# A change to a kernel

A Trainium2 kernel in raw Bass. Each change is traced through the code before it is run; then its result is given, and at the end why.

## The inputs

From the reference program:

~~~python
kernel_name = 'mk_recurrent_d1_jaxref_r4_699e76'
~~~

The reference program's inputs, by name, type and shape:

~~~text
L0_attn_x: float32 [4, 512, 512]
L0_attn_wq: float32 [2048, 512]
L0_attn_wk: float32 [512, 512]
L0_attn_wv: float32 [512, 512]
L0_attn_wo: float32 [512, 2048]
L0_ffn_gate_w: float32 [512, 1536]
L0_ffn_up_w: float32 [512, 1536]
L0_ffn_down_w: float32 [1536, 512]
L0_ffn_gate_scale: float32 [1536]
L0_ffn_up_scale: float32 [1536]
L0_ffn_down_scale: float32 [512]
~~~

## The kernel

This version passes the check below. Parts that the changes do not touch are left out, as marked.

~~~python
from contextlib import ExitStack
import concourse.bass as bass
from concourse import mybir
F32 = mybir.dt.float32
F32R = mybir.dt.float32r
I32 = mybir.dt.int32
ALU = mybir.AluOpType
ACT = mybir.ActivationFunctionType
P = 128
NB, S, D = 4, 512, 512
H, HKV, DH = 16, 4, 128
FF = 1536
EPS = 1e-5
KT = D // P
TT = S // P
MT = FF // P
# ... lines 17 to 20 left out
HALF = S // 2
BLOCKS = [(2, 0, 2, 2, 2), (2, 2, 2, 2, 2), (3, 0, HG, 3, 1), (0, 0, HG, 1, 1), (1, 0, HG, 1, 1), (0, 0, HG, 0, 1)]
NBL = len(BLOCKS)
OTILES = [(slice(0, 2), slice(HALF, S)), (slice(2, 4), slice(HALF, S)),
# ... lines 25 to 39 left out
XRING = 6
ORDER = [1, 2, 3, 0]
LGROUPS = [(0, 2), (2, 4), (4, 8), (8, 12), (12, 16)]
# ... lines 43 to 47 left out
          + [(m, 0, WHOLE) for m in range(SLABS, MT)])
NPIECES = len(PIECES)
UNITS = [(s, m) for m in range(MT) for s in (0, 1)] + [(s, m) for s in (2, 3) for m in range(MT)]
NU = len(UNITS)
UNIT = {sm: u for u, sm in enumerate(UNITS)}
TRING = 3
QK = 1 + HG
VT_AT = {(2, m): 2 * TT + m for m in range(TT)} | {(3, m): 3 * TT + m for m in range(TT)}
NV = NB * TT
# ... lines 57 to 63 stand in the diff
for x, t in enumerate((1, 3, 5, 7, 9, 11, 13, 15)):
    for half in range(2):
        VD_AT[2 + (t + half) // MT, (t + half) % MT] = (x, half)
AW_FROM = 6
EXP_MASK = 0x7F800000
F8_SCALE = 1.5 * 2.0**20
F8_FLOOR = 1.5 * 2.0**14
def attention_mlp_kernel(nc, x_nat, x_t, attn_w, wv_tab, out_w, mlp_w, scales, rope_tab, decay_tab, q_decay_tab,
                         k_decay_tab, ident_in, out):
    ctx = ExitStack()
    with ctx:
        sem = lambda name: ctx.enter_context(nc.semaphore(name))
        def sb(name, shape, dt=F32, scope=ctx):
            return scope.enter_context(nc.sbuf_tensor(name, shape, dt))
# ... lines 78 to 83 stand in the diff
        tail = ExitStack()
        tail_sb = sb("tail_sb", [P, 2, KT, S], scope=tail)
        tail.close()
        xn0 = sb("xn0", [P, 2, KT, S], F32R)
        early = ExitStack()
        wst = sb("wst", [P, WRING, WHOLE], scope=early)
        mag = sb("mag", [P, WHOLE], scope=early)
        fz0 = sb("fz0", [P, 2, S], scope=early)
        early_end = nc.sbuf_base
# ... lines 93 to 95 left out
        vd_split = sb("vd_split", [P, 2, 2, S], F32R, scope=middle)
        v_raw = sb("v_raw", [P, 2, NG, DH], scope=middle)
        vd_sb = sb("vd_sb", [P, 2, S], scope=middle)
# ... lines 99 to 101 left out
        rope = sb("rope", [P, 2, S])
        stage_all = sb("stage", [P, 2 * KT, KT * P])
        stage = stage_all[:, 2 * KT - XRING:, :]
        assert nc.sbuf_base >= early_end + XRING * KT * P * 4
        mlp = ExitStack()
        xn12 = sb("xn12", [P, 2, 2, KT, S], F32R, scope=mlp)
# ... lines 108 to 111 left out
        f_all = sb("f_all", [P, MT, S], scope=mlp)
        fsplit = sb("fsplit", [P, FRING, 2, S], F32R, scope=mlp)
        gout = sb("gout", [P, KT, S], scope=mlp)
        scale_sb = sb("scale_sb", [P, 2 * MT + KT], scope=mlp)
        stats = sb("stats", [P, NB * TT, 6], scope=mlp)
        mv = sb("mv", [P, NB * TT, 2], scope=mlp)
        rs = sb("rs", [P, 4, NB * TT], scope=mlp)
        minus_half = sb("minus_half", [P, TT], scope=mlp)
        floor_b = sb("floor_b", [P, 1], scope=mlp)
# ... lines 121 to 126 stand in the diff
        rot2 = sb("rot2", [P, RRING, S])
        q_r = sb("q_r", [P, 2, HG, S], F32R)
        k_r = sb("k_r", [P, 2, S], F32R)
        kn_r = sb("kn_r", [P, 2, VD, DH], F32R)
        v_r = sb("v_r", [P, 2, TT, DH], F32R)
        vd_r = sb("vd_r", [P, VD, 2, S], F32R)
        d_sb = sb("d_sb", [P, SRING, S])
        d_r = sb("d_r", [P, SRING, 2, S], F32R)
        decay = sb("decay", [P, HG, 2, P])
# ... lines 136 to 139 left out
        o_r = sb("o_r", [P, 2, HG, S], F32R)
        acc = sb("acc", [P, NB, KT, S])
        fin = stage_all[:].rearrange("p (u t) s -> p u t s", t=2)
        bank = [ctx.enter_context(nc.psum_tensor(f"bank{i}", [P, 512], F32)) for i in range(8)]
        down_ps = bank[0:4]
        gu_ps = bank[4:7]
        sc_ps = bank[0:3]
        o_ps = [bank[3], bank[6], bank[7], bank[3]]
        inter_ps = o_ps[0:2]
        proj_ps = [bank[4], bank[5], bank[0], bank[1], bank[2]]
        out_ps = [bank[4], bank[6], bank[5], bank[4]]
        def st_bank(n):
            return bank[7] if is_first(n) else bank[3]
        tail_ps = [bank[5], bank[0], bank[4], bank[1], bank[2], bank[6]]
        TAIL = [(0, slice(HALF, S)), (1, slice(HALF, S)), (2, slice(0, S)), (3, slice(0, S)), (0, slice(0, HALF)), (1, slice(0, HALF))]
        def tail_in(u):
            return tail_sb[:, :, u, :]
        def proj_bank(n, tile):
            return ([bank[4], bank[5], bank[6], bank[4], bank[5]] if is_first(n) else proj_ps)[tile]
        kt_ps = bank[7]
        def v_bank(v):
            return bank[4 + v] if v < TT else bank[v - TT] if v < 2 * TT else bank[7]
        def v_slot(v):
            return v_first[v % VFIRST // 2][:, v % 2] if v < 2 * TT else vs[:, v % VSLOT]
        def v_ring(v):
            return (v % VFIRST, v // VFIRST) if v < 2 * TT else (VFIRST + v % VSLOT, (v - 2 * TT) // VSLOT)
        def xn_of(s):
            return xn12[:, s - 1] if s in (1, 2) else xn0[:]
        x_in = [sem(f"x_in{i}") for i in range(XRING)]
        w_first = [sem(f"w_first{i}") for i in range(SLABS * PARTS)]
        w_in = [sem(f"w_in{i}") for i in range(WRING)]
        const_in = sem("const_in"); ident_sem = sem("ident_sem"); rope_in = sem("rope_in")
        decay_in = sem("decay_in"); k_decay_in = sem("k_decay_in"); xn_in = sem("xn_in")
        aw_in = sem("aw_in"); ow_in = sem("ow_in"); gate_out = sem("gate_out"); xn_out = sem("xn_out"); xn_out0 = sem("xn_out0")
        fin_ld = [sem(f"fin_ld{u}") for u in range(KT)]
        stored = [sem(f"stored{u}") for u in range(KT)]
# ... lines 176 to 181 stand in the diff
        down_d = sem("down_d"); gate_d = sem("gate_d")
        aw_hi = sem("aw_hi"); aw_lo = sem("aw_lo"); ow_hi = sem("ow_hi"); ow_lo = sem("ow_lo")
        proj_d = sem("proj_d"); turned = sem("turned"); rot_d = sem("rot_d"); qk_sum = sem("qk_sum")
        qk_hi = sem("qk_hi"); qk_lo = sem("qk_lo")
        wv_in = [sem(f"wv_in{k}") for k in range(KT)]; wv_hi = sem("wv_hi"); wv_lo = sem("wv_lo")
        v_d = sem("v_d"); v_hi = sem("v_hi"); v_lo = sem("v_lo")
        v_out = [sem(f"v_out{i}") for i in range(VFIRST + VSLOT)]; v_back = [sem(f"v_back{i}") for i in range(VSLOT)]
        raw_d = sem("raw_d"); vd_m = sem("vd_m"); vd_hi = sem("vd_hi"); vd_lo = sem("vd_lo")
        vd_out = [sem("vd_out0"), sem("vd_out1")]
        v_in = sem("v_in"); vd_in = sem("vd_in"); state_d = sem("state_d")
        kt_d = sem("kt_d"); kn_hi = sem("kn_hi"); kn_lo = sem("kn_lo")
        score_d = sem("score_d"); decayed = sem("decayed"); q_decayed = sem("q_decayed")
        d_hi = sem("d_hi"); d_lo = sem("d_lo"); d_used = sem("d_used"); st_hi = sem("st_hi"); st_lo = sem("st_lo")
        o_hi = sem("o_hi"); o_lo = sem("o_lo"); out_d = sem("out_d"); acc_d = sem("acc_d")
        fin_p = sem("fin_p"); fin_d = sem("fin_d")
# ... lines 197 to 203 stand in the diff
            return PARTS * SLABS + 2 * (m - SLABS) + (2 if down else 1)
        def slot(e):
            return (e + VD) % SRING
        def prior(n, e):
            return n * NEL + (e - SRING + 1 if e >= SRING else e + SRING - NEL + 1 if e < NEL - SRING else e - NEL + 1)
        def run_steps(eng, step):
            def group(g, final):
                step(g * NB, g, 0, start=True, final=final)
                with eng.Fori(1, NB - 1) as b:
                    step(b + g * NB, g, b, final=final)
                step(g * NB + (NB - 1), g, NB - 1, edge=not final, final=final, last=final)
            group(0, False)
            with eng.Fori(1, NG - 1) as g:
                group(g, False)
            group(NG - 1, True)
# ... lines 219 to 227 stand in the diff
            def load_w(m):
                if m >= WRING:
                    sp.wait_ge(w_ready, ready(m - WRING, down=True))
                sp.dma_start(wst[:, m % WRING, :], mlp_w[m]).then_inc(w_in[m % WRING], 16)
            def spill_xn(s):
                sp.wait_ge(ln_lo, TT * (s + 1))
                sp.dma_start(xn_dram[ORDER[s]], xn_of(s).bitcast(F32)).then_inc(xn_out0 if s == 0 else xn_out, 16)
            def spill_last(i):
                a, k = i // 2, i % 2 * 2
                sp.wait_ge(ln_lo, NB * TT)
                sp.dma_start(xn_dram[ORDER[NB - 1], :, a, k:k + 2, :], xn0[:, a, k:k + 2, :].bitcast(F32)).then_inc(xn_out, 16)
            def store_gates(s):
                for d in range(KT):
                    sp.wait_ge(gate_d, s * KT + d + 1)
                    sp.dma_start(g_dram[d, :, bass.ts(ORDER[s], S)], gout[:, d, :]).then_inc(gate_out, 16)
# ... lines 243 to 245 left out
            def load_aw(g):
                sp.dma_start(stage[:, 0:PT, :], attn_w[g]).then_inc(aw_in, 16)
            def store_v(v):
                s, j = divmod(v, TT)
                sp.wait_ge(v_lo, v + 1)
                for part in range(2):
                    sp.dma_start(v_dram[ORDER[s], :, :, part, j, :].rearrange("g p e -> p g e"),
                                 v_slot(v)[:, part]).then_inc(v_out[v_ring(v)[0]], 16)
            def fetch_v(x):
                s, j = DECAY_JOBS[x]
                r = REFETCH[x]
                if x == 2:
                    for i in range(VFIRST):
                        sp.wait_ge(v_out[i], 32 * (2 * TT // VFIRST))
                sp.wait_ge(v_out[VFIRST + r], 32 * (TT // VSLOT))
                if x >= 4:
                    sp.wait_ge(raw_d, x - 1)
                for part in range(2):
                    sp.dma_start(vs[:, r, part], v_dram[ORDER[s], :, :, part, j, :].rearrange("g p e -> p g e")).then_inc(v_back[r], 16)
            def store_vd(x, half):
                s, j = DECAY_JOBS[x]
                for g in (2 * half, 2 * half + 1):
                    y = NG * x + g
                    sp.wait_ge(vd_lo, y + 1)
                    sp.dma_start(vd_dram[ORDER[s], g, :, j], vd_split[:, y % 2].bitcast(F32)).then_inc(vd_out[y % 2], 16)
# ... lines 271 to 287 left out
            load_w(3)
            for v in range(TT + 1, 2 * TT):
                store_v(v)
            load_w(4)
            spill_xn(0)
            for i in range(2 * TT, 3 * TT):
                load_x(i)
            load_w(5)
# ... lines 296 to 301 stand in the diff
            for s in (2, 3):
                store_gates(s - 2)
                for m in range(MT):
                    if (s, m) in VT_AT:
# ... lines 306 to 317 stand in the diff
                        sp.dma_start(rope[:], rope_tab).then_inc(rope_in, 16)
            sp.wait_ge(aw_lo, PT)
            sp.dma_start(stage[:, 0:HG, :], out_w[0]).then_inc(ow_in, 16)
            sp.wait_ge(xn_out, 16 * (NB - 2 + SPILL))
            sp.wait_ge(xn_out0, 16)
            for r in range(VSLOT):
                sp.wait_ge(v_out[VFIRST + r], 32 * (2 * TT // VSLOT))
                sp.wait_ge(vd_out[r], 16 * (NG * len(DECAY_JOBS) // 2))
            sp.wait_ge(gu_done, 2 * NU)
# ... lines 327 to 338 left out
            def load_fin(b, u):
                if b >= 1:
                    sp.wait_ge(stored[u], 16 * b)
                sp.dma_start(fin[:, u, 0, :], x_t[u, :, bass.ts(b, S)]).then_inc(fin_ld[u], 16)
                sp.dma_start(fin[:, u, 1, :], g_dram[u, :, bass.ts(b, S)]).then_inc(fin_ld[u], 16)
            def store_fin(b, u):
                sp.wait_ge(fin_d, b * KT + u + 1)
                sp.dma_start(out[u, :, bass.ts(b, S)], fin[:, u, 0, :]).then_inc(stored[u], 16)
            def group(g, final):
                for b in range(NB):
# ... lines 349 to 352 left out
                    if final and b == 0:
                        sp.wait_ge(gate_out, 16 * KT * NB)
# ... lines 355 to 364 left out
                    if b == NB - 1 and not final:
                        sp.wait_ge(aw_lo, g * PT + 2 * PT)
                        sp.dma_start(stage[:, 0:HG, :], out_w[g + 1]).then_inc(ow_in, 16)
# ... lines 368 to 385 left out
            def load_tail(u):
                tokens = slice((NB - 1) * S, NB * S)
                if u == 0:
                    sp.wait_ge(proj_d, NG * NB * PT)
                sp.dma_start(tail_in(u)[:, 0, :], x_t[u, :, tokens]).then_inc(tail_ld[u], 16)
                sp.dma_start(tail_in(u)[:, 1, :], g_dram[u, :, tokens]).then_inc(tail_ld[u], 16)
            def last_stores():
                for k, (u, cols) in enumerate(TAIL):
# ... lines 394 to 396 left out
                    sp.dma_start(out[u, :, (NB - 1) * S + cols.start:(NB - 1) * S + cols.stop],
# ... lines 398 to 405 left out
                sp.wait_ge(stored[u], 16 * (NB - 1))
            sp.wait_ge(tail_stored, 16 * len(TAIL))
        @block.scalar
        def _(act):
            def norm(i):
                act.wait_ge(rstd_d, i // TT + 2)
                act.activation(stage[:, i % XRING, :], stage[:, i % XRING, :], ACT.Identity,
                               bias=nmr[:, i:i + 1], scale=rstd[:, i:i + 1]).then_inc(normed, 1)
# ... lines 414 to 423 stand in the diff
                act.activation(mag[:, c0:c1], mag[:, c0:c1], ACT.Relu, bias=floor_b[:],
                               scale=F8_SCALE).then_inc(k_made, 1)
            def silu_gate(s, m):
                u = UNIT[s, m]
                act.wait_ge(gu_done, 2 * u + 1)
                if s == 0 and m >= 2:
                    act.wait_ge(f_lo, m - 1)
                elif s >= 2:
                    act.wait_ge(f_lo, (s - 1) * MT + m + 1)
                if s == 1 and m in (KT, KT + 2):
                    act.wait_ge(v_out[2 + (m - KT) // 2], 32 * (2 * TT // VFIRST))
                dst = fz0[:, m % 2, :] if s == 0 else f_all[:, m, :]
                act.activation(dst, gu_ps[(2 * u) % 3][:], ACT.Silu, scale=scale_sb[:, m:m + 1]).then_inc(silu_d, 1)
            def fuse_hi(e):
                s, m = divmod(e, MT)
                act.wait_ge(f_d, UNIT[s, m] + 1)
# ... lines 440 to 442 left out
                act.copy(fsplit[:, e % FRING, 0, :], src).then_inc(f_hi, 1)
            def gates(s):
                act.wait_ge(down_d, s * MT + MT)
                if s >= 1:
                    act.wait_ge(gate_out, s * (16 * KT))
                for d in range(KT):
                    act.activation(gout[:, d, :], down_ps[d][:], ACT.Silu,
                                   scale=scale_sb[:, 2 * MT + d:2 * MT + d + 1]).then_inc(gate_d, 1)
            def aw_split_hi(g, t):
                act.wait_ge(aw_in, g * 16 + 16)
                act.copy(aw[:, 0, t, :, :], stage[:, t, :]).then_inc(aw_hi, 1)
            def wv_split_hi(k):
                act.wait_ge(wv_in[k], 16)
                act.copy(wv[:, 0, k, :], wv_raw[:, k, :]).then_inc(wv_hi, 1)
            def v_round(v):
                act.wait_ge(v_d, v + 1)
                r, use = v_ring(v)
                if use >= 1:
                    act.wait_ge(v_out[r], 32 * use)
                if v == 2 * TT:
                    act.wait_ge(w_ready, ready(MT - 1, down=True))
                elif v in (2 * TT + 2, 2 * TT + 3):
                    act.wait_ge(raw_d, v - 2 * TT - 1)
                elif v >= 3 * TT:
                    act.wait_ge(raw_d, v - 3 * TT + 5)
                act.copy(v_slot(v)[:, 0].bitcast(F32R), v_bank(v)[:].rearrange("p (g e) -> p g e", g=NG)).then_inc(v_hi, 1)
            def vd_round(x, half):
                for g in (2 * half, 2 * half + 1):
# ... lines 471 to 474 left out
                    act.copy(vd_split[:, y % 2, 0, :], vd_sb[:, y % 2, :]).then_inc(vd_hi, 1)
# ... lines 476 to 478 left out
            norm_hi(0)
            wv_split_hi(KT - 1)
            for i in range(1, TT):
                norm_hi(i)
# ... lines 483 to 487 left out
            for i in range(TT, 2 * TT):
                norm(i)
# ... lines 490 to 492 left out
            for i in range(TT, 2 * TT):
                norm_hi(i)
# ... lines 495 to 500 left out
            w_floor(5)
            v_round(TT + 2)
            w_floor(6)
            v_round(TT + 3)
            silu_gate(1, 0)
            for m in range(1, MT):
                silu_gate(0, m)
                fuse_hi(m)
# ... lines 509 to 519 stand in the diff
            for s in (2, 3):
                for m in range(MT):
                    if m == 0:
                        gates(s - 2)
                    fuse_hi((s - 1) * MT + m + 1)
                    silu_gate(s, m)
                    if (s, m) in VD_AT:
# ... lines 527 to 537 stand in the diff
                                act.wait_ge(vd_out[r], 16 * (NG * len(DECAY_JOBS) // 2))
                            for r in range(VSLOT):
                                act.wait_ge(v_out[VFIRST + r], 32 * (2 * TT // VSLOT))
                        aw_split_hi(0, m - AW_FROM)
            def ow_split_hi(g, h):
                act.wait_ge(ow_in, g * 16 + 16)
                if h == 0:
                    act.wait_ge(out_d, g * (NB * KT) + KT)
                act.copy(ow[:, 0, h, :], stage[:, h, :]).then_inc(ow_hi, 1)
            def qk_round(n, r):
# ... lines 548 to 552 left out
                act.copy(dst, rot1[:, r % RRING, :]).then_inc(qk_hi, 1)
            def turn(n, r):
# ... lines 555 to 559 left out
                elif r == 0 and not first:
                    act.wait_ge(qk_sum, n * QK)
                act.copy(rot2[0:ROT, r % RRING, :], ps[ROT:, :])
                act.copy(rot2[ROT:, r % RRING, :], ps[0:ROT, :]).then_inc(turned, 1)
            def kn_round(n):
                act.wait_ge(kt_d, n + 1)
                act.copy(kn_r[:, 0, :, :], kt_ps[:, 0:HALF].rearrange("p (t e) -> p t e", t=VD)).then_inc(kn_hi, 1)
            def st_round(n):
                act.wait_ge(state_d, n + 1)
                act.copy(st_r[:, 0, :, :], st_bank(n)[:].rearrange("p (h e) -> p h e", h=HG)).then_inc(st_hi, 1)
            def decayed_round(n, e):
# ... lines 571 to 578 left out
                act.copy(d_r[:, slot(e), 0, :], d_sb[:, slot(e), :]).then_inc(d_hi, 1)
# ... lines 580 to 600 left out
            def o_round(n, i):
# ... lines 602 to 605 left out
                act.copy(o_r[:, 0, hs, qs], o_ps[i][:].rearrange("p (h c) -> p h c", h=hs.stop - hs.start)).then_inc(o_hi, 1)
            def step(n, g, b, start=False, edge=False, final=False, last=False):
# ... lines 608 to 615 left out
                elif not last:
# ... lines 617 to 625 left out
                if edge:
                    beside = {r: [lambda t=t: aw_split_hi(g + 1, t) for t in ts] for r, ts in ((0, (3, 4)),)}
# ... lines 628 to 637 left out
            projections(0, {1: [lambda: fuse_hi(first + 3)], -1: [lambda: fuse_hi(first + 4)],
                            2: [lambda: fuse_hi(first + 5)],
                            3: [lambda: fuse_hi(first + 6), lambda: fuse_hi(first + 7)],
                            4: [lambda: fuse_hi(first + 8), lambda: fuse_hi(first + 9)],
                            QK: [lambda: fuse_hi(first + 10), lambda: fuse_hi(first + 11)],
                            "state": [lambda: gates(NB - 1)]})
            for t in range(1, HEAD):
                decayed_round(0, SC + t)
            run_steps(act, step)
# ... lines 647 to 654 stand in the diff
                for i in range(i0, i1):
                    dve.bn_aggr(mv[:, i, :], stats[:, i, :]).then_inc(aggr_d, 1)
                dve.wait_ge(aggr_d, i1)
                dve.tensor_scalar(rs[:, 0, i0:i1], mv[:, i0:i1, 1], EPS, None, ALU.add).then_inc(var_d, 1)
            def inv_std(grp):
                i0, i1 = LGROUPS[grp]
                c = 3 * grp
                guess = rs[:, 1, i0:i1]
                dve.wait_ge(pow_d, grp + 1)
                dve.tensor_tensor(rs[:, 2, i0:i1], guess, rs[:, 0, i0:i1], ALU.mult).then_inc(newton, 1)
                dve.wait_ge(newton, c + 1)
                dve.scalar_tensor_tensor(out=rs[:, 3, i0:i1], in0=rs[:, 2, i0:i1], scalar=-0.5, in1=guess,
                                         op0=ALU.mult, op1=ALU.mult).then_inc(newton, 1)
                dve.wait_ge(newton, c + 2)
                dve.scalar_tensor_tensor(out=rstd[:, i0:i1], in0=rs[:, 3, i0:i1], scalar=1.5, in1=guess,
                                         op0=ALU.add, op1=ALU.mult).then_inc(newton, 1)
                dve.wait_ge(newton, c + 3)
                dve.scalar_tensor_tensor(out=nmr[:, i0:i1], in0=mv[:, i0:i1, 0], scalar=-1.0, in1=rstd[:, i0:i1],
                                         op0=ALU.mult, op1=ALU.mult).then_inc(rstd_d, 1)
            def norm(i):
                dve.wait_ge(rstd_d, 1 if i < LGROUPS[0][1] else 2)
                dve.tensor_scalar(stage[:, i % XRING, :], stage[:, i % XRING, :], rstd[:, i:i + 1], nmr[:, i:i + 1],
                                  ALU.mult, ALU.add).then_inc(normed, 1)
            def norm_lo(i):
                s, j = divmod(i, TT)
# ... lines 680 to 685 stand in the diff
                if m < SLABS:
                    dve.wait_ge(w_first[q], 16)
                else:
                    dve.wait_ge(w_in[m % WRING], 16 * ((m - SLABS) // WRING + 1))
                if m >= SLABS:
                    dve.wait_ge(w_ready, ready(m - 1, down=True))
                elif m == 1:
                    dve.wait_ge(w_ready, ready(0, down=True) if c0 >= GU else c0 // (KT * P) + 1)
                dve.tensor_scalar(mag[:, c0:c1].bitcast(I32), wst[:, m % WRING, c0:c1].bitcast(I32),
                                  EXP_MASK, None, ALU.bitwise_and).then_inc(k_exp, 1)
            def w_round(q):
                m, c0, c1 = PIECES[q]
                dve.wait_ge(k_made, q + 1)
                dve.scalar_tensor_tensor(out=wst[:, m % WRING, c0:c1], in0=mag[:, c0:c1], scalar=F8_FLOOR,
                                         in1=wst[:, m % WRING, c0:c1], op0=ALU.add, op1=ALU.subtract).then_inc(k_neg, 1)
                dve.wait_ge(k_neg, q + 1)
                if c0 < GU:
                    top = min(c1, GU)
                    dve.scalar_tensor_tensor(out=gu_w[:, m].rearrange("p a k c -> p (a k c)")[:, c0:top],
                                             in0=mag[:, c0:top], scalar=F8_FLOOR, in1=wst[:, m % WRING, c0:top],
                                             op0=ALU.add, op1=ALU.subtract).then_inc(w_ready, 1)
                if c1 > GU:
                    dve.scalar_tensor_tensor(out=dn_w[:, m].rearrange("p k c -> p (k c)"), in0=mag[:, GU:c1], scalar=F8_FLOOR,
                                             in1=wst[:, m % WRING, GU:c1], op0=ALU.add, op1=ALU.subtract).then_inc(w_ready, 1)
            def fuse(s, m):
                u = UNIT[s, m]
                f = fz0[:, m % 2, :] if s == 0 else f_all[:, m, :]
                dve.wait_ge(gu_done, 2 * u + 2)
                dve.wait_ge(silu_d, u + 1)
                dve.scalar_tensor_tensor(out=f, in0=gu_ps[(2 * u + 1) % 3][:], scalar=scale_sb[:, MT + m:MT + m + 1],
                                         in1=f, op0=ALU.mult, op1=ALU.mult).then_inc(f_d, 1)
            def wv_split_lo(k):
                dve.wait_ge(wv_hi, k + 1)
                dve.tensor_tensor(wv[:, 1, k, :], wv_raw[:, k, :], wv[:, 0, k, :].bitcast(F32), ALU.subtract).then_inc(wv_lo, 1)
            def v_rest(v):
                dve.wait_ge(v_hi, v + 1)
                dve.tensor_tensor(v_slot(v)[:, 1].bitcast(F32R), v_bank(v)[:].rearrange("p (g e) -> p g e", g=NG),
                                  v_slot(v)[:, 0], ALU.subtract).then_inc(v_lo, 1)
            def vd_mult(x, half):
                s, j = DECAY_JOBS[x]
                if half == 0:
                    if x in REFETCH:
                        dve.wait_ge(v_back[x % VSLOT], 32 if x in (2, 3) else 64)
                    else:
                        dve.wait_ge(v_lo, s * TT + j + 1)
                    dve.tensor_tensor(v_raw[:, x % 2], vs[:, x % VSLOT, 0], vs[:, x % VSLOT, 1], ALU.add).then_inc(raw_d, 1)
                dve.wait_ge(raw_d, x + 1)
                for g in (2 * half, 2 * half + 1):
# ... lines 734 to 736 left out
                    dve.tensor_tensor(vd_sb[:, g % 2, :].rearrange("p (h e) -> p h e", h=HG),
                                      v_raw[:, x % 2, g, :].unsqueeze(1).broadcast_to([P, HG, DH]),
                                      k_decay[:, g, j, :].unsqueeze(2).broadcast_to([P, HG, DH]), ALU.mult).then_inc(vd_m, 1)
            def vd_rest(x, half):
                for g in (2 * half, 2 * half + 1):
                    y = NG * x + g
                    dve.wait_ge(vd_hi, y + 1)
                    dve.tensor_tensor(vd_split[:, y % 2, 1, :], vd_sb[:, y % 2, :], vd_split[:, y % 2, 0, :].bitcast(F32),
                                      ALU.subtract).then_inc(vd_lo, 1)
            def aw_split_lo(g, t):
                dve.wait_ge(aw_hi, g * PT + t + 1)
                dve.tensor_tensor(aw[:, 1, t, :, :],
                                  stage[:, t, :].rearrange("p (k c) -> p k c", k=KT),
                                  aw[:, 0, t, :, :].bitcast(F32), ALU.subtract).then_inc(aw_lo, 1)
# ... lines 751 to 757 left out
            norm(0)
            norm(1)
            inv_std(1)
            norm(2)
            norm(3)
            wv_split_lo(0)
            wv_split_lo(1)
            norm_lo(0)
            wv_split_lo(2)
            wv_split_lo(3)
            for i in range(1, TT):
                norm_lo(i)
# ... lines 770 to 786 left out
            for i in range(TT, 2 * TT):
                norm_lo(i)
# ... lines 789 to 800 left out
            for m in range(1, MT):
                if m + 1 < MT:
                    w_round(PARTS * SLABS + m + 1 - SLABS)
                fuse(0, m)
                if m + 2 < MT:
                    w_exponent(PARTS * SLABS + m + 2 - SLABS)
                if m in (4, 5):
                    tile_stats(2 * TT + 2 * (m - 4))
                    tile_stats(2 * TT + 2 * (m - 4) + 1)
                if m == 5:
# ... lines 811 to 819 stand in the diff
                    if s == 2 and m < 2:
                        tile_stats(3 * TT + 2 * m)
                        tile_stats(3 * TT + 2 * m + 1)
                    if s == 2 and m == 1:
                        mean_var(4)
                    if s == 2 and m == 2:
                        inv_std(4)
                    if (s, m) in VD_AT:
                        vd_mult(*VD_AT[s, m])
                    fuse(s, m)
                    if (s, m) in VD_AT:
# ... lines 831 to 838 stand in the diff
                dve.wait_ge(ow_hi, g * HG + h + 1)
                dve.tensor_tensor(ow[:, 1, h, :], stage[:, h, :], ow[:, 0, h, :].bitcast(F32),
                                  ALU.subtract).then_inc(ow_lo, 1)
            dve.wait_ge(rope_in, 16)
            def rotate(n, r):
                first = is_first(n)
                dve.wait_ge(turned, n * QK + r + 1)
                if r >= RRING:
# ... lines 847 to 851 left out
                elif r == 0 and not first:
                    dve.wait_ge(qk_lo, n * QK)
                    dve.wait_ge(q_decayed, n * HG)
                dve.tensor_tensor(rot1[:, r % RRING, :], proj_bank(n, r)[:], rope[:, 0, :], ALU.mult)
                dve.tensor_tensor(rot2[:, r % RRING, :], rot2[:, r % RRING, :], rope[:, 1, :],
                                  ALU.mult).then_inc(rot_d, 1)
            def qk_rest(n, r):
                dve.wait_ge(qk_hi, n * QK + r + 1)
                dst, hi = (k_r[:, 1, :], k_r[:, 0, :]) if r == 0 else (q_r[:, 1, r - 1, :], q_r[:, 0, r - 1, :])
                dve.tensor_tensor(dst, rot1[:, r % RRING, :], hi.bitcast(F32), ALU.subtract).then_inc(qk_lo, 1)
            def q_decay_head(n, h):
# ... lines 863 to 865 left out
                dve.tensor_tensor(d_sb[:, slot(e), bass.ts(h % 2, HALF)], rot1[:, (h + 1) % RRING, HALF:S],
                                  q_decay[:, h, :], ALU.mult).then_inc(q_decayed, 1)
            def kn_rest(n):
                dve.wait_ge(kn_hi, n + 1)
                dve.tensor_tensor(kn_r[:, 1, :, :], kt_ps[:, 0:HALF].rearrange("p (t e) -> p t e", t=VD),
                                  kn_r[:, 0, :, :].bitcast(F32), ALU.subtract).then_inc(kn_lo, 1)
            def st_rest(n):
                dve.wait_ge(st_hi, n + 1)
                dve.tensor_tensor(st_r[:, 1, :, :], st_bank(n)[:].rearrange("p (h e) -> p h e", h=HG),
                                  st_r[:, 0, :, :].bitcast(F32), ALU.subtract).then_inc(st_lo, 1)
# ... lines 876 to 894 left out
            def decay_block(n, t):
                j, h0, nh, i0, ni = BLOCKS[t]
# ... lines 897 to 903 left out
                dve.tensor_tensor(by_head(d_sb[:, slot(e), :]), by_head(sc_ps[t % TRING][:]),
                                  decay[:, h0:h0 + nh, i0 - j:i0 - j + ni, :], ALU.mult).then_inc(decayed, 1)
            def o_rest(n, i):
                dve.wait_ge(o_hi, n * NOT + i + 1)
                hs, qs = OTILES[i]
                dve.tensor_tensor(o_r[:, 1, hs, qs], o_ps[i][:].rearrange("p (h c) -> p h c", h=hs.stop - hs.start),
                                  o_r[:, 0, hs, qs].bitcast(F32), ALU.subtract).then_inc(o_lo, 1)
# ... lines 911 to 916 left out
            def finish(n, b, u):
                dve.wait_ge(acc_d, n * KT + KT + u + 1)
                dve.wait_ge(fin_ld[u], b * 32 + 32)
                dve.tensor_tensor(fin[:, u, 1, :], acc[:, b, u, :], fin[:, u, 1, :], ALU.mult).then_inc(fin_p, 1)
                dve.wait_ge(fin_p, b * KT + u + 1)
                dve.tensor_tensor(fin[:, u, 0, :], fin[:, u, 1, :], fin[:, u, 0, :], ALU.add).then_inc(fin_d, 1)
            def tail_piece(k):
# ... lines 924 to 931 left out
                dve.tensor_tensor(gate, acc[:, b, u, cols], gate, ALU.mult).then_inc(tail_p, 1)
                dve.wait_ge(tail_p, k + 1)
                dve.tensor_tensor(x, gate, x, ALU.add).then_inc(tail_d, 1)
            def step(n, g, b, start=False, edge=False, final=False, last=False):
# ... lines 936 to 947 left out
                elif not last:
# ... lines 949 to 962 left out
                if edge:
                    beside = {r: [lambda t=t: aw_split_lo(g + 1, t) for t in ts] for r, ts in ((0, (3, 4)),)}
# ... lines 965 to 983 left out
        def _(pool):
# ... lines 985 to 987 left out
            def power(grp):
                i0, i1 = LGROUPS[grp]
                pool.wait_ge(var_d, grp + 1)
                pool.tensor_tensor(rs[:, 1, i0:i1], rs[:, 0, i0:i1], minus_half[:, 0:i1 - i0], ALU.pow).then_inc(pow_d, 1)
            def fuse_rest(e):
# ... lines 993 to 995 left out
                pool.tensor_tensor(fsplit[:, e % FRING, 1, :], src, fsplit[:, e % FRING, 0, :].bitcast(F32),
                                   ALU.subtract).then_inc(f_lo, 1)
# ... lines 998 to 1010 left out
            def decayed_rest(n, e):
                pool.wait_ge(d_hi, n * NEL + e + 1)
                pool.tensor_tensor(d_r[:, slot(e), 1, :], d_sb[:, slot(e), :],
                                   d_r[:, slot(e), 0, :].bitcast(F32), ALU.subtract).then_inc(d_lo, 1)
# ... lines 1015 to 1025 left out
            def finish(n, b, u):
                pool.wait_ge(acc_d, n * KT + KT + u + 1)
                pool.wait_ge(fin_ld[u], b * 32 + 32)
                pool.tensor_tensor(fin[:, u, 1, :], acc[:, b, u, :], fin[:, u, 1, :], ALU.mult).then_inc(fin_p, 1)
# ... lines 1030 to 1052 left out
        def _(pe):
# ... lines 1054 to 1058 left out
            def v_part(v, parts):
                s, j = divmod(v, TT)
                for x in parts:
                    a, c = SPLIT[x]
                    last = products(v_bank(v)[:], [(xn_of(s)[:, a, k, bass.ts(j, P)], wv[:, c, k, :]) for k in range(KT)],
                                    start=x == 0, stop=x == len(SPLIT) - 1)
                return last
            def v_first_high(v):
                pe.wait_ge(ln_hi, v + 1)
                if v == 0:
                    pe.wait_ge(wv_hi, KT)
                v_part(v, (0,))
            def v_first_rest(v):
                if v == 0:
                    pe.wait_ge(wv_lo, KT)
                pe.wait_ge(ln_lo, v + 1)
                v_part(v, (1, 2)).then_inc(v_d, 1)
            def v_tile(v):
                if v < 2 * TT:
# ... lines 1078 to 1083 stand in the diff
            def ln_transpose(i):
# ... lines 1085 to 1094 stand in the diff
            def free_bank(q):
                if q >= 3:
                    pe.wait_ge(f_d if (q - 3) % 2 else silu_d, (q - 3) // 2 + 1)
                else:
                    pe.wait_ge(v_lo, q + 1)
            def gate_up_half(u, side, part):
                s, m = UNITS[u]
                return products(gu_ps[(2 * u + side) % 3][:], [(gu_w[:, m, side, k, :], xn_of(s)[:, part, k, :]) for k in range(KT)],
                                start=(part == 0), stop=(part == 1))
            def gate_up(u):
                s, m = UNITS[u]
                for side in range(2):
                    if s == 0:
                        pe.wait_ge(w_ready, 2 * m + side + 1 if m < SLABS else ready(m))
                    elif m == 0:
                        pe.wait_ge(ln_lo, TT * (s + 1))
# ... lines 1111 to 1113 left out
                    last.then_inc(gu_done, 1)
            def down(e):
# ... lines 1116 to 1119 left out
                if e == 0:
                    pe.wait_ge(v_lo, 2 * TT)
                elif m == 0:
# ... lines 1123 to 1128 left out
            ln_transpose(0)
            ln_transpose(1)
            v_first_high(0)
            ln_transpose(2)
            v_first_high(1)
            ln_transpose(3)
            v_first_high(2)
            v_first_high(3)
            for v in range(TT):
                v_first_rest(v)
            gate_up(UNIT[0, 0])
            for i in range(TT, 2 * TT):
                ln_transpose(i)
            for v in range(TT, 2 * TT):
                v_tile(v)
            gate_up(UNIT[1, 0])
# ... lines 1145 to 1152 stand in the diff
                down(m)
            for s in (2, 3):
                for m in range(MT):
# ... lines 1156 to 1163 stand in the diff
                if g_edge is not None:
                    pe.wait_ge(aw_lo, g_edge * PT + tile + 1)
                if tile == 0 and not first:
                    pe.wait_ge(xn_in, n * 16)
                if first and tile == 0:
                    pe.wait_ge(f_d, NU - 1)
                elif first and tile == 1:
                    pe.wait_ge(silu_d, NU)
                elif first and tile == 2:
                    pe.wait_ge(f_d, NU)
                elif first:
                    pe.wait_ge(rot_d, tile - 2)
                elif tile == 0:
                    pe.wait_ge(rot_d, n * QK)
                    pe.wait_ge(acc_d, n * KT)
                elif tile >= 2:
# ... lines 1180 to 1182 left out
            def transpose_k(n):
# ... lines 1184 to 1186 left out
                else:
                    pe.wait_ge(v_lo, NV)
                for j in range(VD):
                    last = pe.transpose(kt_ps[:, bass.ts(j, P)], rot1[:, 0, bass.ts(j, P)], ident[:])
# ... lines 1191 to 1199 left out
            def inter(n):
# ... lines 1201 to 1205 left out
                for x in range(QD):
                    pe.wait_ge(d_lo, n * NEL + x + 1)
                    tile = inter_ps[x][:].rearrange("p (h c) -> p h c", h=2)
                    for h in range(2):
                        last = products(tile[:, h, :], [(st_r[:, a, 2 * x + h, :], d_r[:, slot(x), c, bass.ts(h, HALF)])
# ... lines 1211 to 1219 left out
            def scores(n, t):
                j, h0, nh, i0, ni = BLOCKS[t]
# ... lines 1222 to 1227 left out
                products(sc_ps[t % TRING][:], [(k_r[:, a, bass.ts(j, P)], q_r[:, c, h0:h0 + nh, i0 * P:(i0 + ni) * P])
                                               for a, c in SPLIT]).then_inc(score_d, 1)
            def times_v(n, t):
                j, h0, nh, i0, ni = BLOCKS[t]
# ... lines 1232 to 1243 left out
                else:
                    x = OF_BLOCK[t]
                    products(o_ps[x][:], pairs(slice(0, S)), start=t in (3, 5), stop=t in ODONE).then_inc(d_used, 1)
            def last_out_projection(n):
                pe.wait_ge(acc_d, n * KT + KT)
                for k, (u, cols) in enumerate(TAIL):
                    if k == 0:
                        pe.wait_ge(o_lo, n * NOT + 2)
                    elif k == 2:
                        pe.wait_ge(o_lo, n * NOT + NOT)
                    products(tail_ps[k][:, 0:cols.stop - cols.start], [(ow[:, a, h, bass.ts(u, P)], o_r[:, c, h, cols])
                                                                       for h in range(HG) for a, c in SPLIT]).then_inc(tail_out, 1)
            def out_projection(n, g, u):
                if u == 0:
                    pe.wait_ge(rot_d, n * QK + QK + 1)
                elif u == 2:
                    pe.wait_ge(rot_d, n * QK + QK + 2)
                elif u == KT - 1:
                    pe.wait_ge(acc_d, n * KT + KT + 1)
                products(out_ps[u][:], [(ow[:, a, h, bass.ts(u, P)], o_r[:, c, h, :])
# ... lines 1264 to 1314 left out
def _constants():
# ... lines 1316 to 1318 left out
    angle = (np.arange(S, dtype=f)[:, None] * inv[None, :]).astype(f).T.astype(np.float64)
# ... lines 1320 to 1327 left out
    q_decay = np.broadcast_to(q_decay, (NG, P, HG, HALF)).astype(f)
    k_decay = np.exp(-lam[:, None] * np.arange(HALF - 1, -1, -1)).reshape(NG, HG, VD, P).transpose(3, 0, 2, 1).astype(f)
    c = np.ascontiguousarray
    return rope, c(decay), c(q_decay), c(k_decay), np.eye(P, dtype=f)
def kernel(L0_attn_x, L0_attn_wq, L0_attn_wk, L0_attn_wv, L0_attn_wo, L0_ffn_gate_w, L0_ffn_up_w, L0_ffn_down_w,
# ... lines 1333 to 1338 left out
    x_nat = c(x.reshape(NB, TT, P, D).transpose(0, 2, 1, 3))
    x_t = c(x.reshape(NB * S, KT, P).transpose(1, 2, 0))
# ... lines 1341 to 1351 left out
    arrays = {"x_nat": x_nat, "x_t": x_t, "attn_w": attn_w, "wv_tab": wv_tab, "out_w": out_w, "mlp_w": mlp_w, "scales": scales,
              "rope": rope, "decay": decay, "q_decay": q_decay, "k_decay": k_decay, "ident": ident}
    nc = bacc.Bacc("TRN2", target_bir_lowering=False, num_devices=1, dynamic_dma_scratch_size=1024)
    args = [nc.dram_tensor(f"in_{k}", a.shape, F32, kind="ExternalInput").ap() for k, a in arrays.items()]
    out = nc.dram_tensor("out_t", (KT, P, NB * S), F32, kind="ExternalOutput").ap()
# ... lines 1357 to 1359 left out
    return got.reshape(D, NB, S).transpose(1, 2, 0)
~~~

## The check

Each version is built for the chip and then run in the instruction-level simulator with its race detector on. The run must end, and the outputs must be finite and agree with the reference within bounds. A version can fail by a data race, a semaphore race, a deadlock, NaN or inf, wrong values, a read of memory that it has not written, or a refusal by the build. The simulator fills memory that was never written with NaN and refuses most reads of bytes that still belong to an earlier tile. The race detector takes semaphore waits and drains, with what follows from them, as order. Queue order serves between TensorE's matmuls and transposes, except in the row-tile case below; on another engine it does not order a compute instruction's write after an earlier compute instruction's read, whatever the distance. It also counts as data races, when nothing orders them, two engines on one PSUM bank and 32-partition quadrant, reads included; two matmuls from different row tiles of one tiling mode into one bank and quadrant; and two Pool instructions in which different Q7 cores both read or both write the same 16 partitions, the cores being counted from each operand's start partition. A wait on an engine's compute instruction covers its earlier compute instructions. Most reads of SBUF or PSUM bytes last written under another tensor's name are refused, padding included.

## Change 1, to the kernel above

~~~diff
--- before.py
+++ after.py
@@ -57,7 +57,8 @@
 VSLOT = 2
 VFIRST = 4
 SPILL = 4
-LND = 4
+NAT = [i % XRING for i in range(3 * TT)] + [4, 5, 0, 1]
+TURNED = {2: [0, 1, 2, 3], 3: [2, 3, 4, 5]}
 DECAY_JOBS = [(2, 0), (2, 1), (0, 0), (0, 1), (1, 0), (1, 1), (3, 0), (3, 1)]
 REFETCH = {2: 0, 3: 1, 4: 0, 5: 1}
 VD_AT = {}
@@ -78,6 +79,7 @@
         v_dram = nc.dram_tensor("v_split", (NB, NG, P, 2, TT, DH), F32, kind="Internal").ap()
         vd_dram = nc.dram_tensor("v_decayed", (NB, NG, P, VD, 2, S), F32, kind="Internal").ap()
         xn_dram = nc.dram_tensor("xn_split", (NB, P, 2, KT, S), F32, kind="Internal").ap()
+        row_dram = nc.dram_tensor("ln_rows", (2, 2, TT, P), F32, kind="Internal").ap()
         g_dram = nc.dram_tensor("mlp_gate", (KT, P, NB * S), F32, kind="Internal").ap()
         ident = sb("ident", [P, P])
         k_decay = sb("k_decay", [P, NG, VD, HG])
@@ -121,6 +123,7 @@
         rstd = sb("rstd", [P, NB * TT], scope=mlp)
         nmr = sb("nmr", [P, NB * TT], scope=mlp)
         mlp.close()
+        rows = gout[:, 0:2, :]
         wv_raw = f_all[:, MT - KT:MT, :]
         v_first = [t.rearrange("p (r a) (g e) -> p r a g e", r=2, g=NG) for t in (gout[:], f_all[:, KT:2 * KT, :])]
         rot1 = sb("rot1", [P, RRING, S])
@@ -176,6 +179,7 @@
         tail_ld = [sem(f"tail_ld{u}") for u in range(KT)]; tail_stored = sem("tail_stored")
         stats_d = sem("stats_d"); aggr_d = sem("aggr_d"); var_d = sem("var_d"); pow_c = sem("pow_c"); pow_d = sem("pow_d")
         floor_c = sem("floor_c"); newton = sem("newton"); rstd_d = sem("rstd_d")
+        row_out = sem("row_out"); row_in = sem("row_in"); xt_in = [sem(f"xt_in{k}") for k in range(KT)]; centred = sem("centred"); scaled = sem("scaled")
         normed = sem("normed"); ln_t = sem("ln_t"); ln_hi = sem("ln_hi"); ln_lo = sem("ln_lo")
         k_exp = sem("k_exp"); k_made = sem("k_made"); k_neg = sem("k_neg"); w_ready = sem("w_ready")
         gu_done = sem("gu_done"); silu_d = sem("silu_d"); f_d = sem("f_d"); f_hi = sem("f_hi"); f_lo = sem("f_lo")
@@ -197,7 +201,7 @@
         tail_out = sem("tail_out"); tail_acc = sem("tail_acc"); tail_p = sem("tail_p"); tail_d = sem("tail_d")
         block = ctx.enter_context(nc.Block())
         def ln_ps(i):
-            return bank[i % TT] if i < 2 * TT else bank[7]
+            return bank[i % TT]
         def ready(m, down=False):
             if m < SLABS:
                 return 2 * SLABS + m + 1 if down else 2 * m + 2
@@ -219,9 +223,33 @@
         @block.sync
         def _(sp):
             def load_x(i):
-                if i >= XRING:
+                if i >= 3 * TT + 2:
+                    sp.wait_ge(ln_lo, 2 * TT + NAT[i] + 1)
+                elif i >= 3 * TT:
+                    sp.wait_ge(stats_d, i - 1)
+                elif i >= XRING:
                     sp.wait_ge(ln_t, i - XRING + 1)
-                sp.dma_start(stage[:, i % XRING, :], x_nat[ORDER[i // TT], :, i % TT, :]).then_inc(x_in[i % XRING], 16)
+                sp.dma_start(stage[:, NAT[i], :], x_nat[ORDER[i // TT], :, i % TT, :]).then_inc(x_in[NAT[i]], 16)
+            def load_rows(s):
+                sp.wait_ge(rstd_d, s + 2)
+                i0, i1 = s * TT, s * TT + TT
+                sp.dma_start(row_dram[s - 2, 0].rearrange("t p -> p t"), mv[:, i0:i1, 0], allow_slow_non_contiguous=True).then_inc(row_out, 16)
+                sp.dma_start(row_dram[s - 2, 1].rearrange("t p -> p t"), rstd[:, i0:i1], allow_slow_non_contiguous=True).then_inc(row_out, 16)
+                for k in range(KT):
+                    if s == 2:
+                        sp.wait_ge(ln_t if k < 2 else stats_d, 2 * TT if k < 2 else 2 * TT + k - 1)
+                    else:
+                        sp.wait_ge(ln_lo if k < 2 else stats_d, 2 * TT + k + 3 if k < 2 else 3 * TT + k - 1)
+                    sp.dma_start(stage[:, TURNED[s][k], :], x_t[k, :, bass.ts(ORDER[s], S)]).then_inc(xt_in[k], 16)
+                if s == 2:
+                    for r in range(2):
+                        sp.wait_ge(v_out[r], 32 * (2 * TT // VFIRST))
+                else:
+                    sp.wait_ge(gate_out, 16 * KT)
+                sp.wait_ge(row_out, 32 * (s - 1))
+                for r in range(2):
+                    row = row_dram[s - 2, r].rearrange("t p -> (t p)")
+                    sp.dma_start(rows[:, r, :], row.unsqueeze(0).broadcast_to([P, S])).then_inc(row_in, 16)
             def load_piece(q):
                 m, c0, c1 = PIECES[q]
                 sp.dma_start(wst[:, m, c0:c1], mlp_w[m, :, c0:c1]).then_inc(w_first[q], 16)
@@ -296,6 +324,7 @@
             spill_xn(1)
             for m in range(6, MT):
                 load_w(m)
+            load_rows(2)
             for i in range(3 * TT, 4 * TT):
                 load_x(i)
             spill_xn(2)
@@ -306,12 +335,14 @@
                         store_v(VT_AT[s, m])
                     if (s, m) in VD_AT:
                         store_vd(*VD_AT[s, m])
+                    if s == 2 and m == 2:
+                        load_rows(3)
                     if s == 2 and m in (3, 5, 7, 9):
                         fetch_v((m + 1) // 2)
                     if s == 2 and m >= MT - SPILL:
                         spill_last(m - (MT - SPILL))
                     if (s, m) == (2, MT - SPILL):
-                        sp.wait_ge(ln_t, NB * TT)
+                        sp.wait_ge(ln_lo, NB * TT)
                         sp.dma_start(stage[:, 0:PT, :], attn_w[0]).then_inc(aw_in, 16)
                     if (s, m) == (3, TT):
                         sp.wait_ge(vd_lo, NG * len(DECAY_JOBS))
@@ -414,10 +445,14 @@
             def norm_hi(i):
                 s, j = divmod(i, TT)
                 act.wait_ge(ln_t, i + 1)
-                if i == 3 * TT:
-                    act.wait_ge(xn_out0, 16)
                 act.copy(xn_of(s)[:, 0, :, bass.ts(j, P)],
                          ln_ps(i)[:].rearrange("p (k c) -> p k c", k=KT)).then_inc(ln_hi, 1)
+            def norm_t_hi(s, k):
+                act.wait_ge(scaled, (s - 2) * KT + k + 1)
+                if s == 3 and k == 0:
+                    act.wait_ge(xn_out0, 16)
+                    act.wait_ge(gu_done, 2 * UNIT[1, MT - 1] + 2)
+                act.copy(xn_of(s)[:, 0, k, :], stage[:, TURNED[s][k], :]).then_inc(ln_hi, 1)
             def w_floor(q):
                 m, c0, c1 = PIECES[q]
                 act.wait_ge(k_exp, q + 1)
@@ -509,11 +544,9 @@
                 silu_gate(1, m)
                 if m + 2 < MT:
                     w_floor(PARTS * SLABS + m + 2 - SLABS)
-                if m in (6, 7):
-                    norm(2 * TT + 2 * (m - 6))
-                    norm(2 * TT + 2 * (m - 6) + 1)
-                if 7 <= m < 7 + TT:
-                    norm_hi(2 * TT + m - 7)
+                if m in (MT - 2, MT - 1):
+                    norm_t_hi(2, 2 * (m - MT + 2))
+                    norm_t_hi(2, 2 * (m - MT + 2) + 1)
             fuse_hi(MT)
             for r in range(2):
                 act.wait_ge(v_out[r], 32 * (2 * TT // VFIRST))
@@ -527,11 +560,9 @@
                         vd_round(*VD_AT[s, m])
                     if (s, m) in VT_AT:
                         v_round(VT_AT[s, m])
-                    if s == 2 and m in (2, 3):
-                        norm(3 * TT + 2 * (m - 2))
-                        norm(3 * TT + 2 * (m - 2) + 1)
-                    if s == 2 and LND <= m < LND + TT:
-                        norm_hi(3 * TT + m - LND)
+                    if s == 2 and m in (5, 6):
+                        norm_t_hi(3, 2 * (m - 5))
+                        norm_t_hi(3, 2 * (m - 5) + 1)
                     if s == 3 and AW_FROM <= m < AW_FROM + PT:
                         if m == AW_FROM:
                             for r in range(2):
@@ -647,8 +678,8 @@
         @block.vector
         def _(dve):
             def tile_stats(i):
-                dve.wait_ge(x_in[i % XRING], 16 * (i // XRING + 1))
-                dve.bn_stats(stats[:, i, :], stage[:, i % XRING, :]).then_inc(stats_d, 1)
+                dve.wait_ge(x_in[NAT[i]], 16 * (NAT[:i].count(NAT[i]) + 1))
+                dve.bn_stats(stats[:, i, :], stage[:, NAT[i], :]).then_inc(stats_d, 1)
             def mean_var(grp):
                 i0, i1 = LGROUPS[grp]
                 dve.wait_ge(stats_d, i1)
@@ -680,6 +711,21 @@
                 dve.wait_ge(ln_hi, i + 1)
                 hi, lo = (xn_of(s)[:, part, :, bass.ts(j, P)] for part in range(2))
                 dve.tensor_tensor(lo, ln_ps(i)[:].rearrange("p (k c) -> p k c", k=KT), hi.bitcast(F32),
+                                  ALU.subtract).then_inc(ln_lo, 1)
+            def norm_t(s, ks):
+                dve.wait_ge(row_in, 32 * (s - 1))
+                c = (s - 2) * KT
+                for k in ks:
+                    dve.wait_ge(xt_in[k], 16 * (s - 1))
+                    xt = stage[:, TURNED[s][k], :]
+                    dve.tensor_tensor(xt, xt, rows[:, 0, :], ALU.subtract).then_inc(centred, 1)
+                for k in ks:
+                    dve.wait_ge(centred, c + k + 1)
+                    xt = stage[:, TURNED[s][k], :]
+                    dve.tensor_tensor(xt, xt, rows[:, 1, :], ALU.mult).then_inc(scaled, 1)
+            def norm_t_lo(s, k):
+                dve.wait_ge(ln_hi, s * TT + k + 1)
+                dve.tensor_tensor(xn_of(s)[:, 1, k, :], stage[:, TURNED[s][k], :], xn_of(s)[:, 0, k, :].bitcast(F32),
                                   ALU.subtract).then_inc(ln_lo, 1)
             def w_exponent(q):
                 m, c0, c1 = PIECES[q]
@@ -811,9 +857,14 @@
                     mean_var(3)
                 if m == 6:
                     inv_std(3)
-                if 7 <= m < 7 + TT:
-                    norm_lo(2 * TT + m - 7)
+                if m in (MT - 2, MT - 1):
+                    norm_t(2, (2 * (m - MT + 2), 2 * (m - MT + 2) + 1))
+                if m == MT - 1:
+                    norm_t_lo(2, 0)
+                    norm_t_lo(2, 1)
                 fuse(1, m)
+            norm_t_lo(2, 2)
+            norm_t_lo(2, 3)
             dve.wait_ge(k_decay_in, 16)
             for s in (2, 3):
                 for m in range(MT):
@@ -831,8 +882,11 @@
                         vd_rest(*VD_AT[s, m])
                     if (s, m) in VT_AT:
                         v_rest(VT_AT[s, m])
-                    if s == 2 and LND <= m < LND + TT:
-                        norm_lo(3 * TT + m - LND)
+                    if s == 2 and m in (5, 6):
+                        norm_t(3, (2 * (m - 5), 2 * (m - 5) + 1))
+                    if s == 2 and m in (6, 7):
+                        norm_t_lo(3, 2 * (m - 6))
+                        norm_t_lo(3, 2 * (m - 6) + 1)
                     if s == 3 and AW_FROM <= m < AW_FROM + PT:
                         aw_split_lo(0, m - AW_FROM)
             def ow_split_lo(g, h):
@@ -1078,6 +1132,7 @@
                     pe.wait_ge(ln_lo, v + 1)
                 elif v in (2 * TT, 3 * TT):
                     pe.wait_ge(ln_lo, v + TT)
+                    pe.wait_ge(v_lo, v)
                 else:
                     pe.wait_ge(v_lo, v)
                 v_part(v, range(len(SPLIT))).then_inc(v_d, 1)
@@ -1085,10 +1140,6 @@
                 pe.wait_ge(normed, i + 1)
                 if TT <= i < 2 * TT:
                     pe.wait_ge(ln_lo, i - TT + 1)
-                elif i in (2 * TT, 3 * TT):
-                    pe.wait_ge(v_lo, i)
-                elif i > 2 * TT:
-                    pe.wait_ge(ln_lo, i)
                 for k in range(KT):
                     last = pe.transpose(ln_ps(i)[:, bass.ts(k, P)], stage[:, i % XRING, bass.ts(k, P)], ident[:])
                 last.then_inc(ln_t, 1)
@@ -1145,8 +1196,6 @@
             for m in range(1, MT):
                 gate_up(UNIT[0, m])
                 gate_up(UNIT[1, m])
-                if 7 <= m < 7 + TT:
-                    ln_transpose(2 * TT + m - 7)
                 if m >= FLAG:
                     down(m - FLAG)
             for m in range(MT - FLAG, MT):
@@ -1156,8 +1205,6 @@
                     gate_up(UNIT[s, m])
                     if (s, m) in VT_AT:
                         v_tile(VT_AT[s, m])
-                    if s == 2 and LND <= m < LND + TT:
-                        ln_transpose(3 * TT + m - LND)
                     down((s - 1) * MT + m)
             def project(n, tile, g_edge=None):
                 first = is_first(n)
~~~

### Trace

1. The diff, in order.
- NAT maps tiles 0..11 to slots i%6 and tiles 12..15 to 4, 5, 0, 1. TURNED gives slots 0-3 for s=2 and 2-5 for s=3.
- `row_dram` is new in DRAM, and `rows` is a view of `gout[:, 0:2, :]`.
- Semaphores `row_out`, `row_in`, `xt_in[4]`, `centred` and `scaled` are new.
- `ln_ps` no longer uses bank 7.
- SP: `load_x` gets new waits, `load_rows` is new and called for s=2 and s=3, and the attn_w load waits on `ln_lo`.
- ACT: `norm_t_hi` replaces `norm`/`norm_hi` for i>=8.
- DVE: `tile_stats` uses NAT; `norm_t` and `norm_t_lo` are new.
- PE: transposes for i>=8 go, and `v_tile` gains `pe.wait_ge(v_lo, v)`.

2. `load_x` reuse of stage slots. Tiles 6..11 wait `ln_t` 1..6, the transpose of tile i-6. Tile 12 (slot 4) waits `stats_d` 11, the stats of tile 10, which sat in 10%6=4; tile 13 waits 12 for tile 11 in slot 5. Those tiles are no longer normalised in place, so the stats are their only readers. Tile 14 (slot 0) waits `ln_lo` 2*4+0+1=9, that is `norm_t_lo(2, 0)`, and tile 15 waits 10. ACT's read of slot 0 precedes through `ln_hi`. Every reuse is covered.

3. `x_in` counts. Tile 12: slot 4 occurs at 4 and 10, so 48 is awaited; tile 14: slot 0 at 0 and 6, so 48. Each slot receives one DMA at a time and the next is issued after the earlier use, so no early partial count can fill a wait.

4. `load_rows(2)` targets. For k=0,1 (slots 0,1, last tiles 6,7) `ln_t` 8 is the last transpose. For k=2,3 `stats_d` 9 and 10 are the stats of tiles 8 and 9 in slots 2 and 3. `load_rows(3)`: k=0,1 wait `ln_lo` 11 and 12, which are `norm_t_lo(2, 2)` and `(2, 3)` in slots 2 and 3; k=2,3 wait `stats_d` 13 and 14, tiles 12 and 13 in slots 4 and 5. All match.

5. Are the statistics complete when stored? `rstd_d` s+2 gives 4 for s=2, group (8, 12), and 5 for s=3, group (12, 16). The `rstd_d` increment sits on nmr, behind `newton` c+3, so rstd and mv are ready. `mean_var(4)` writes columns 12..15 while the first DMA reads 8..11: disjoint.

6. DRAM round trip. The Trainium skill's DMA page says one queue does not order a dependent DMA, only the full completion count does. `row_out` reaches 32 after both s=2 writes and 64 after both s=3 writes; SP waits `32 * (s - 1)` before reading. The s=3 writes are issued after the 32 wait, so neither wait is met by a mixture. `row_in` and `xt_in` go 32/64 and 16/32; s=3 increments follow `rstd_d` 5, after DVE's first waits. No semaphore race.

7. Does `rows` overwrite live `gout`? v_first slots v%4=0,1 occupy gout. Rings 0 and 1 get v=0,4 and 1,5, two DMAs each, total 64; SP waits 32*(8//4)=64 on both. Then gates(0) writes gout on ACT after ACT itself waited `scaled` 4 in `norm_t_hi(2, 3)`, which covers DVE's reads. For s=3 SP waits `gate_out` 64, all four stores of gates(0). gates(1) at s=3 follows `scaled` 8. The bytes stay under the name gout, written by the DMA before the read.

8. DVE chain. `norm_t(2, (0, 1))`: two in-place subtracts bring `centred` to 2; the multiplies wait 1 and 2. For s=3, c=4. ACT waits `scaled` (s-2)*4+k+1: 1..4, then 5..8. `norm_t_lo` waits `ln_hi` 9..12 and 13..16, the exact totals. Operands are F32 SBUF, with F32R outputs as in `norm_lo`; same partitions, legal on the Vector engine.

9. Values. x_nat puts token t*128+p at partition p, tile t; `row_dram[t, p]` flattened as (t p) gives token order, matching x_t columns `bass.ts(ORDER[s], S)`. x_t[k] holds channels k*128+p on partitions, the layout the transposes produced in `xn[:, 0, k, :]`. (x-mean)*rstd equals x*rstd+nmr up to rounding.

10. xn0 reuse at s=3. The ACT wait moves to `norm_t_hi(3, 0)`: `xn_out0` 16 and `gu_done` 2*23+2=48. The latter covers PE's reads of xn0 for s=0, v tiles included. DVE's part-1 write follows through `ln_hi`. xn12[:, 1] is new storage for s=2. PE reads wait `ln_lo` 12 and 16 in `gate_up`, m=0, and in `v_tile` for v=8 and 12.

11. Removed PE transposes carried bank 7 waits on `v_lo`. Bank 7 now holds v=3, then 8..15. `v_tile(8)` waits `v_lo` 8, `v_tile(12)` waits 12, the others wait v. DVE's last read and ACT's earlier one are thus done. No collision.

12. Could it deadlock around MT-2? SP reaches `load_rows(2)` after `load_w(11)`, whose wait lies on an earlier `w_ready` (WRING's line is left out). DVE at m=10 has done `w_round`, `fuse(0, 10)`, and `inv_std(3)` at m=6; SP then needs only DMA counts. ACT at m=10 does silu(0), fuse_hi, silu(1), then waits `scaled` 1, 2; DVE supplies them before `fuse(1, 10)`, which needs the silu already done. At m=11 DVE runs `norm_t(2, (2, 3))`, then lo 0 and 1 on `ln_hi` 9, 10 from m=10; lo 2 and 3 come after the loop, when ACT has passed silu(1, 11). No cycle.

13. At s=2: SP m=2 waits `rstd_d` 5, given by DVE at m=2 in `inv_std(4)` ahead of its fuse; tiles 14, 15 were loaded on `ln_lo` 9 and 10. DVE at m=5 needs fetch_v(2), SP m=3, then `row_in` 64. ACT at m=5 has passed silu and vd_round before `scaled`. DVE's lo at m=6 needs `ln_hi` 13, 14 from ACT m=5; m=7 needs 15, 16. SP reaches `ln_lo` 16 at m=8. It advances.

14. attn_w into slots 0..4 after `ln_lo` 16: the last stage readers are lo (3, ·), and the stats of 14, 15 were earlier on DVE. Covered. The two row stores use 4-byte pieces with `allow_slow_non_contiguous=True`; 512 elements, far below descriptor limits. Whether the builder takes that keyword is not shown.

15. Forecast: no fault found. The riskiest access is the row broadcast into gout between v_first and gates; `v_out` 64, `gate_out` 64 and the ACT waits on `scaled` close it. The residue is left-out lines and the DMA keyword.

Verdict before the run: it passes the check (chance of passing: 85 in 100).

### Result

The version passed the check. It also gave the right result on a Trainium2 chip.

## Why change 1 passed

A near version was refused by the build:

~~~text
ValueError: Your last dimension for ln_rows ap.ap=[[1, 128], [128, 4]] isn't contiguous! This results in O(n) DMAs for 1 element each. Fix or silence with `dma_start(..., allow_slow_non_contiguous=True)` or `with nc.allow_non_contiguous_dma(reason=...)`, which add [1, 1] padding
  line 1404, in kernel: attention_mlp_kernel(nc, *args, out)
  line 223, in attention_mlp_kernel: @block.sync
  line 327, in _: load_rows(2)
  line 236, in load_rows: sp.dma_start(row_dram[s - 2, 0].rearrange("t p -> p t"), mv[:, i0:i1, 0]).then_inc(row_out, 16)
~~~

From that version to this one:

~~~diff
--- before.py
+++ after.py
@@ -180,5 +180,5 @@
         stats_d = sem("stats_d"); aggr_d = sem("aggr_d"); var_d = sem("var_d"); pow_c = sem("pow_c"); pow_d = sem("pow_d")
         floor_c = sem("floor_c"); newton = sem("newton"); rstd_d = sem("rstd_d")
-        row_out = sem("row_out"); row_in = sem("row_in"); xt_in = sem("xt_in"); centred = sem("centred"); scaled = sem("scaled")
+        row_out = sem("row_out"); row_in = sem("row_in"); xt_in = [sem(f"xt_in{k}") for k in range(KT)]; centred = sem("centred"); scaled = sem("scaled")
         normed = sem("normed"); ln_t = sem("ln_t"); ln_hi = sem("ln_hi"); ln_lo = sem("ln_lo")
         k_exp = sem("k_exp"); k_made = sem("k_made"); k_neg = sem("k_neg"); w_ready = sem("w_ready")
@@ -234,6 +234,6 @@
                 sp.wait_ge(rstd_d, s + 2)
                 i0, i1 = s * TT, s * TT + TT
-                sp.dma_start(row_dram[s - 2, 0].rearrange("t p -> p t"), mv[:, i0:i1, 0]).then_inc(row_out, 16)
-                sp.dma_start(row_dram[s - 2, 1].rearrange("t p -> p t"), rstd[:, i0:i1]).then_inc(row_out, 16)
+                sp.dma_start(row_dram[s - 2, 0].rearrange("t p -> p t"), mv[:, i0:i1, 0], allow_slow_non_contiguous=True).then_inc(row_out, 16)
+                sp.dma_start(row_dram[s - 2, 1].rearrange("t p -> p t"), rstd[:, i0:i1], allow_slow_non_contiguous=True).then_inc(row_out, 16)
                 for k in range(KT):
                     if s == 2:
@@ -241,5 +241,5 @@
                     else:
                         sp.wait_ge(ln_lo if k < 2 else stats_d, 2 * TT + k + 3 if k < 2 else 3 * TT + k - 1)
-                    sp.dma_start(stage[:, TURNED[s][k], :], x_t[k, :, bass.ts(ORDER[s], S)]).then_inc(xt_in, 16)
+                    sp.dma_start(stage[:, TURNED[s][k], :], x_t[k, :, bass.ts(ORDER[s], S)]).then_inc(xt_in[k], 16)
                 if s == 2:
                     for r in range(2):
@@ -717,5 +717,5 @@
                 c = (s - 2) * KT
                 for k in ks:
-                    dve.wait_ge(xt_in, 16 * (c + k + 1))
+                    dve.wait_ge(xt_in[k], 16 * (s - 1))
                     xt = stage[:, TURNED[s][k], :]
                     dve.tensor_tensor(xt, xt, rows[:, 0, :], ALU.subtract).then_inc(centred, 1)
~~~

The change is easiest to break at the DRAM round trip of the row statistics. The writes use `row_dram[s - 2, 0].rearrange("t p -> p t")`, whose last dimension is 4 elements stepped by 128.

The near version issued that write without a keyword, and the build refused it: "Your last dimension for ln_rows ap.ap=[[1, 128], [128, 4]] isn't contiguous!". The passing lines that bear on this message differ by `allow_slow_non_contiguous=True` on both writes. The two versions also differ in `xt_in`: the near version counted all four `x_t` loads on one semaphore and waited for `16 * (c + k + 1)`, which increments of a later load in flight could help to fill. The message does not concern that, and the build stopped before it could be tested. The builder's message decides this rule. The second write has the same destination pattern; the build stopped at the first, so the second without the keyword was not run. The Trainium skill's DMA page treats such a last dimension as one descriptor per element, a cost: 512 elements per write here.

Order is kept by `sp.wait_ge(row_out, 32 * (s - 1))`: 32 after the two s=2 writes, 64 after the two s=3 writes. The DMA page says only the full completion count orders a dependent DMA.

The broadcast into `rows`, which lies over `gout`, follows `v_out[0]` and `v_out[1]` at 32 * (8 // 4) = 64 for s=2 and `gate_out` at 16 * 4 = 64 for s=3. `gates(0)` and `gates(1)` run after ACT has waited for `scaled` 4 and 8, so the rows are read before they are overwritten.

The trace in hindsight. The forecast was right. Steps 6 and 7 decided it: `row_out` 32 and 64, then `v_out` 64 and `gate_out` 64 around `rows`. Step 14 added the right doubt, the keyword on the row stores; the near version's refusal shows that the stores need it, or the `nc.allow_non_contiguous_dma` form that the message also names, and the pass shows that the builder takes it. Step 12 rested in part on `WRING`, whose line is left out, and the span "slots 0..4" in step 14 on `PT`, whose definition is not printed. The result raises nothing against either.

To carry over. When a change sends a [128, 4] tile to DRAM through a transposing `rearrange`, check that the last dimension is contiguous or that the call carries `allow_slow_non_contiguous=True` or stands under `nc.allow_non_contiguous_dma`, and that the read back waits for the full count of all the writes.
